# A change to a kernel

A Trainium2 kernel in raw Bass for eight cores. Each change is traced through the code before it is run; then its result is given, and at the end why.

## The inputs

From the reference program:

~~~python
kernel_name = 'mk_recurrent_d1_jaxref_1024_c9f6b4'
~~~

The reference program's inputs, by name, type and shape, before any split over the cores:

~~~text
L0_attn_x: float32 [8, 2048, 1024]
L0_attn_Wq: float32 [1024, 1024]
L0_attn_Wk: float32 [1024, 1024]
L0_attn_Wv: float32 [1024, 1024]
L0_attn_Wg: float32 [1024, 1024]
L0_attn_Wo_r: float32 [1024, 1024]
L0_attn_a_r: float32 [1024]
L0_attn_b_r: float32 [1024]
L0_attn_Wqkv: float32 [3072, 1024]
L0_attn_Wo_o: float32 [1024, 1024]
L0_attn_a_o: float32 [1024]
L0_attn_b_o: float32 [1024]
L0_ffn_w_gate: float32 [4096, 1024]
L0_ffn_w_up: float32 [4096, 1024]
L0_ffn_w_down: float32 [1024, 4096]
~~~

## The kernel

This version passes the check below. Parts that the changes do not touch are left out, as marked.

~~~python
import math
import contextlib
import numpy as np
import ml_dtypes
import concourse.bass as bass
import concourse.mybir as mybir
from concourse.bass_utils import run_bass_kernel_spmd
F32 = mybir.dt.float32
BF16 = mybir.dt.bfloat16
F16 = mybir.dt.float16
AX = mybir.AxisListType.X
ALU = mybir.AluOpType
ACT = mybir.ActivationFunctionType
N, D, NT, ND = 2048, 1024, 16, 8
HR, HO, HP, INNER = 8, 16, 8, 4096
# ... lines 16 to 23 left out
class Ch:
# ... lines 25 to 27 left out
    def inc(self, inst, k=1):
        inst.then_inc(self.h, k)
        self.n += k
        return self.n
class Builder:
# ... lines 33 to 63 left out
    def build(self):
        nc = self.nc
        with contextlib.ExitStack() as es:
            E = es.enter_context
# ... lines 68 to 72 left out
            self.c1536 = E(nc.sbuf_tensor("c1536", [128, 1], F32))
# ... lines 74 to 145 left out
class Prep:
    RING, LOADS = 40, 8
    def __init__(self, bld, es):
        nc = bld.nc
        self.bld = bld
        E = es.enter_context
        sb = lambda n, s, dt=F32: E(nc.sbuf_tensor("p_" + n, s, dt))
        sem = lambda n: E(nc.semaphore("p_" + n))
# ... lines 154 to 164 left out
        self.st = [sem(f"st{i}") for i in range(4)]
        self.as_s, self.tot_s, self.pm_s, self.sc_s = sem("as"), sem("tot"), sem("pm"), sem("sc")
        self.lt_s, self.tq, self.tp, self.ev = sem("lt"), sem("tq"), sem("tp"), sem("ev")
        self.dv = Ch(es, nc, "p_dv")
# ... lines 169 to 210 left out
    def dve_scale(self, ve, name):
# ... lines 212 to 214 left out
        ve.reduce_sum(out=self.tot[:, c:c + 1], in_=self.asum[:, b:b + cnt],
                      axis=AX).then_inc(self.tot_s)
        ve.wait_ge(self.pm_s, c + 1)
        self.dv.inc(ve.tensor_scalar(out=self.bld.wsc[:, c:c + 1], in0=self.pm[:, c:c + 1],
                                     scalar1=1.0 / (cnt * 128 * D), scalar2=1e-5,
                                     op0=ALU.mult, op1=ALU.max))
        ve.wait_ge(self.dv.h, self.dv.n)
        ve.tensor_scalar_mul(out=self.thr[:, c:c + 1], in0=self.bld.wsc[:, c:c + 1], scalar1=0.5)
        self.dv.inc(ve.tensor_scalar_mul(out=self.thr[:, 16 + c:17 + c],
                                         in0=self.bld.wsc[:, c:c + 1], scalar1=-0.5))
# ... lines 225 to 232 left out
        ve.tensor_scalar(out=self.lt[j % 3][:], in0=self.w[j % self.RING][:],
                         scalar1=self.thr[:, 16 + c:17 + c], scalar2=None,
                         op0=ALU.is_lt).then_inc(self.lt_s)
# ... lines 236 to 265 left out
class Bit:
    def bit_init(self, bld, es, pre):
        nc = bld.nc
        self.bld, self.nc, self.pre = bld, nc, pre
        E = es.enter_context
        sb = lambda n, s, dt=F32: E(nc.sbuf_tensor(pre + n, s, dt))
        sem = lambda n: E(nc.semaphore(pre + n))
        self.sb, self.sem = sb, sem
        self.hs = sb("hs", [128, 2, NT])
        self.mx = sb("mx", [128, NT])
        self.mn = sb("mn", [128, NT])
# ... lines 277 to 283 left out
        self.stA = sb("stA", [128, NT])
        self.stB = sb("stB", [128, NT])
# ... lines 286 to 291 left out
        self.qz, self.tq, self.tev = sem("qz"), sem("tq"), sem("tev")
# ... lines 293 to 295 left out
        self.mvs, self.ivs, self.us, self.th, self.sq = (
            sem("mvs"), sem("ivs"), sem("us"), sem("th"), sem("sq"))
        self.pl = Ch(es, nc, pre + "pl")
        self.dv = Ch(es, nc, pre + "dv")
    def dvw(self, ve, inst):
        self.dv.inc(inst)
        ve.wait_ge(self.dv.h, self.dv.n)
    def plw(self, ge, inst):
        self.pl.inc(inst)
        ge.wait_ge(self.pl.h, self.pl.n)
# ... lines 306 to 312 left out
        self.dvw(ve, ve.tensor_copy(out=gm[:, 0:2], in_=self.pS[0][:, 0:2]))
        self.dvw(ve, ve.scalar_tensor_tensor(out=gm[:, 2:3], in0=mean, scalar=mean, in1=gm[:, 1:2],
                                             op0=ALU.mult, op1=ALU.subtract))
        ve.tensor_scalar(out=gm[:, 3:4], in0=gm[:, 2:3], scalar1=-1.0, scalar2=1e-5,
                         op0=ALU.mult, op1=ALU.add).then_inc(self.gv)
        ve.tensor_scalar_mul(out=gm[:, 4:5], in0=mean, scalar1=-1.0)
        self.dvw(ve, ve.tensor_scalar(out=self.mt1[:], in0=self.mn[:], scalar1=mean, scalar2=-1.0,
                                      op0=ALU.subtract, op1=ALU.mult))
        self.dvw(ve, ve.scalar_tensor_tensor(out=self.mm_[:], in0=self.mx[:], scalar=mean,
                                             in1=self.mt1[:], op0=ALU.subtract, op1=ALU.max))
        ve.wait_ge(self.gpw, k)
        self.dvw(ve, ve.tensor_scalar_max(out=self.mc[:], in0=self.mm_[:], scalar1=self.gp[:, 2:3]))
        self.dvw(ve, ve.reciprocal(out=self.rec[:], in_=self.mc[:]))
        self.dvw(ve, ve.tensor_scalar_mul(out=self.stA[:], in0=self.rec[:], scalar1=127.0))
        ve.tensor_scalar(out=self.stB[:], in0=self.stA[:], scalar1=gm[:, 4:5], scalar2=1536.0,
                         op0=ALU.mult, op1=ALU.add).then_inc(self.ab)
        self.dvw(ve, ve.tensor_scalar(out=r_out, in0=self.mc[:], scalar1=self.gp[:, 1:2],
                                      scalar2=cw, op0=ALU.mult, op1=ALU.mult))
    def pool_stat(self, ge, k):
        ge.wait_ge(self.gv, k)
        self.plw(ge, ge.tensor_tensor(out=self.gp[:, 0:1], in0=self.gm[:, 3:4],
                                      in1=self.half[:, 0:1], op=ALU.pow))
        ge.tensor_tensor(out=self.gp[:, 1:2], in0=self.gm[:, 3:4],
                         in1=self.half[:, 1:2], op=ALU.pow)
        ge.tensor_scalar(out=self.gp[:, 2:3], in0=self.gp[:, 0:1], scalar1=1e-5, scalar2=None,
                         op0=ALU.mult).then_inc(self.gpw)
# ... lines 339 to 341 left out
        self.plw(ge, ge.tensor_tensor(out=self.iv[s][:, 0:1], in0=self.mv[s][:, 1:2],
                                      in1=self.half[:, 0:1], op=ALU.pow))
        self.plw(ge, ge.tensor_scalar(out=self.iv[s][:, 1:2], in0=self.iv[s][:, 0:1],
                                      scalar1=math.sqrt(1024.0 / 1023.0), scalar2=1e-6,
                                      op0=ALU.mult, op1=ALU.add))
        ge.tensor_tensor(out=self.iv[s][:, 2:3], in0=self.iv[s][:, 1:2],
                         in1=self.half[:, 2:3], op=ALU.pow).then_inc(self.ivs)
class Ret(Bit):
    UNITS = [(ncc, mt) for ncc in (3, 2, 1, 0) for mt in range(4 * ncc + 4)]
    def __init__(self, bld, es):
        self.bit_init(bld, es, "r_")
        nc, sb, sem = self.nc, self.sb, self.sem
        E = es.enter_context
# ... lines 355 to 360 left out
        self.qs = [sb(f"qs{i}", [128, N], BF16) for i in range(2)]
        self.ks = [sb(f"ks{i}", [128, N], BF16) for i in range(2)]
        self.pp = [sb(f"pp{i}", [128, 512], BF16) for i in range(6)]
        self.xs = [sb(f"xs{i}", [128, D]) for i in range(3)]
        self.yq = [sb(f"yq{i}", [128, D], F16) for i in range(3)]
# ... lines 366 to 378 left out
        self.pS = [E(nc.psum_tensor(f"r_pS{i}", [128, 1024], F32)) for i in range(2)]
        self.pV = [E(nc.psum_tensor(f"r_pV{i}", [128, 512], F32)) for i in range(2)]
# ... lines 381 to 391 left out
        self.qk, self.qe, self.ke = sem("qk"), sem("qe"), sem("ke")
# ... lines 393 to 410 left out
        sy.dma_start(out=self.xs[k % 3][:], in_=src[i * 128:(i + 1) * 128, :]).then_inc(
            self.xl[k % 3], 16)
# ... lines 413 to 417 left out
        sy.dma_start(out=dst[:].rearrange("p i a c -> p i (a c)"),
                     in_=self.bld.tiles(name, 0, 8)).then_inc(sem, 16)
# ... lines 420 to 466 left out
    def pe_t(self, te, k, i):
        te.wait_ge(self.qz, k + 1)
        if i >= 2:
            te.wait_ge(self.tev, k - 1)
        pt = self.pV[i % 2][:].bitcast(F16)
        for j in range(8):
            ins = te.transpose(pt[:, j * 128:(j + 1) * 128],
                               self.yq[k % 3][:, j * 128:(j + 1) * 128], self.bld.id16[:])
        ins.then_inc(self.tq)
# ... lines 476 to 569 left out
    def act_q(self, se, k, src, i):
        if k >= 3:
            se.wait_ge(self.tq, k - 2)
        se.activation(out=self.yq[k % 3][:], in_=src, func=ACT.Identity,
                      scale=self.stA[:, i:i + 1], bias=self.stB[:, i:i + 1]).then_inc(self.qz)
# ... lines 575 to 621 left out
        se.activation(out=self.jk[0][:], in_=self.vy[:, i, :], func=ACT.Identity,
                      accum_out=self.hs[:, 0, i:i + 1])
        se.activation(out=self.jk[1][:], in_=self.vy[:, i, :], func=ACT.Square,
                      accum_out=self.hs[:, 1, i:i + 1]).then_inc(self.sq)
    def act_qe(self, se, h, c):
        se.wait_ge(self.qk, 8 * h + 2 * c + 1)
        se.activation(out=self.qs[h % 2][:, c * 512:(c + 1) * 512], in_=self.pJ[0][:],
                      func=ACT.Identity).then_inc(self.qe)
# ... lines 630 to 641 left out
    def u_buf(self, i):
        return self.qs[i % 2][:].bitcast(F32)
    def dve_moments(self, ve, s, src):
        ve.bn_stats(out=self.bst[s][:, 0, :], in_=src[:, 0:512])
# ... lines 646 to 656 left out
    def dve_tev(self, ve, k, i, out):
        ve.wait_ge(self.tq, k + 1)
        ve.tensor_scalar_add(out=out, in0=self.pV[i % 2][:].bitcast(F16).rearrange(
            "p (a c) -> p a c", a=8), scalar1=-1536.0).then_inc(self.tev)
# ... lines 661 to 668 left out
    def dve_ke(self, ve, h, c):
        ve.wait_ge(self.qk, 8 * h + 2 * c + 2)
        ve.tensor_copy(out=self.ks[h % 2][:, c * 512:(c + 1) * 512],
                       in_=self.pJ[1][:]).then_inc(self.ke)
    def dve_yd(self, ve, m):
# ... lines 674 to 676 left out
        ve.tensor_tensor(
# ... lines 678 to 680 left out
            op=ALU.mult).then_inc(self.yd)
# ... lines 682 to 701 left out
    def dve(self, ve):
# ... lines 703 to 715 left out
        ve.tensor_reduce(out=self.t2[:, 0:2], in_=self.hs[:], axis=AX, op=ALU.add).then_inc(self.hst)
# ... lines 717 to 725 left out
        for u in range(HR * self.nU):
            h, i = divmod(u, self.nU)
            ncc, mt = self.UNITS[i]
            if not self.on_act[i]:
# ... lines 730 to 735 left out
                if mt >= 4 * ncc:
                    ve.tensor_tensor(out=dst, in0=src, in1=self.cm[:, 0:512 - lo],
                                     op=ALU.mult).then_inc(self.pd)
# ... lines 739 to 746 left out
        for i in range(NT + 2):
            if i < NT:
                if i >= 2:
                    ve.wait_ge(self.ivs, i - 1)
# ... lines 751 to 755 left out
            if i >= 2:
                j = i - 2
                y = self.vy[:, j, :]
                ve.wait_ge(self.th, j + 1)
                ve.tensor_tensor(out=y, in0=self.tt_[j % 2][:], in1=self.gs[:, j, :],
                                 op=ALU.mult).then_inc(self.pr)
# ... lines 762 to 764 left out
        ve.wait_ge(self.dv.h, self.dv.n)
        ve.wait_ge(self.sq, 2 * NT)
        ve.tensor_reduce(out=self.t2[:, 0:2], in_=self.hs[:], axis=AX, op=ALU.add).then_inc(self.hst)
        self.dve_stat(ve, 2, self.cw[:, 1:2], self.so[:])
        self.dve_tev(ve, NT, 0, self.yqT[0][:])
        for i in range(NT):
# ... lines 771 to 777 left out
            ve.scalar_tensor_tensor(out=self.xs[k % 3][:], in0=self.pS[i % 2][:],
                                    scalar=self.so[:, i:i + 1], in1=self.xs[k % 3][:],
                                    op0=ALU.mult, op1=ALU.add).then_inc(self.e2)
    def dve_u(self, ve, i):
        s = i % 2
        ve.wait_ge(self.ivs, i + 1)
        if i >= 2:
            ve.wait_ge(self.th, i - 1)
# ... lines 786 to 788 left out
        ve.scalar_tensor_tensor(out=self.u_buf(i), in0=self.u_buf(i), scalar=self.iv[s][:, 2:3],
                                in1=self.bR[:], op0=ALU.mult, op1=ALU.add).then_inc(self.us)
class Ffn:
    H = NT // 2
    def __init__(self, bld, es):
        nc = bld.nc
        self.bld = bld
        E = es.enter_context
# ... lines 797 to 813 left out
        self.pS = [E(nc.psum_tensor(f"f_pS{i}", [128, 1024], F32)) for i in range(3)]
# ... lines 815 to 818 left out
        self.rs = sem("rs")
        self.qz, self.tp, self.te = sem("qz"), sem("tp"), sem("te")
# ... lines 821 to 824 left out
    def dvw(self, ve, inst):
        self.dv.inc(inst)
        ve.wait_ge(self.dv.h, self.dv.n)
    def done(self, eng):
        for s in range(3):
            eng.wait_ge(self.gst[s], 16 * ((NT + 2 - s) // 3))
# ... lines 831 to 850 left out
    def sp(self, sy):
        for i in range(NT):
            if i >= 3:
                sy.wait_ge(self.qz, i - 2)
# ... lines 855 to 873 left out
    def pe_t(self, te, k):
        te.wait_ge(self.qz, k + 1)
        if k >= 2:
            te.wait_ge(self.te, k - 1)
        for j in range(8):
            cols = slice(j * 128, (j + 1) * 128)
            ins = te.transpose(self.pT[k % 2][:, cols], self.q16[k % 3][:, cols], self.bld.id16[:])
        ins.then_inc(self.tp)
# ... lines 882 to 931 left out
    def act_q(self, se, k, src, scale):
        if k >= 3:
            se.wait_ge(self.tp, k - 2)
        se.activation(out=self.q16[k % 3][:], in_=src, func=ACT.Identity, scale=scale,
                      bias=self.bld.c1536[:]).then_inc(self.qz)
    def act(self, se):
        se.wait_ge(self.rs, 1)
# ... lines 939 to 941 left out
        for half in range(2):
            for n in range(64 * half, 64 * half + 64):
# ... lines 944 to 947 left out
                se.activation(out=self.gt[n % 3][:], in_=self.pS[n % 3][:, 0:512], func=ACT.Silu,
                              scale=self.rg[:, t:t + 1]).then_inc(self.fg)
            se.wait_ge(self.s2, half + 1)
            for i in range(self.H + 1):
# ... lines 952 to 956 left out
                if i >= 1:
# ... lines 958 to 960 left out
                    se.activation(out=self.xs[(t - 1) % 3][:], in_=self.pS[(i - 1) % 3][:],
                                  func=ACT.Silu, scale=self.r2[:, i - 1:i]).then_inc(self.dg)
# ... lines 963 to 966 left out
    def dve(self, ve):
# ... lines 968 to 970 left out
        ve.tensor_scalar_mul(out=self.ru[:], in0=self.bld.xfr[:], scalar1=w("wup")).then_inc(self.rs)
        ve.wait_ge(self.rs, 1)
        for i in range(NT):
            self.dve_te(ve, i, self.xqT[:, :, i * 128:(i + 1) * 128])
        for half in range(2):
            for n in range(64 * half, 64 * half + 65):
                ic, i = divmod(n - 64 * half, self.H)
                t = half * self.H + i
                if ic < 8:
                    ve.wait_ge(self.fg, n + 1)
                    ve.scalar_tensor_tensor(out=self.gu[:, i, ic * 512:(ic + 1) * 512],
                                            in0=self.pS[n % 3][:, 512:1024],
                                            scalar=self.ru[:, t:t + 1], in1=self.gt[n % 3][:],
                                            op0=ALU.mult, op1=ALU.mult).then_inc(self.fu)
# ... lines 985 to 990 left out
            ve.wait_ge(self.dv.h, self.dv.n)
# ... lines 992 to 1004 left out
class Ode(Bit):
    def __init__(self, bld, es):
        self.bit_init(bld, es, "o_")
        nc, sb, sem = self.nc, self.sb, self.sem
        E = es.enter_context
# ... lines 1010 to 1019 left out
        self.rbc = sb("rbc", [128, N])
        self.yq = [sb(f"yq{i}", [128, D], F16) for i in range(3)]
        self.zt = [sb(f"zt{i}", [128, D]) for i in range(2)]
        self.ac = [sb(f"ac{i}", [128, D]) for i in range(2)]
# ... lines 1024 to 1029 stand in the diff
        self.sd = sb("sd", [128, NT])
        self.ex = sb("ex", [128, 4])
        self.idf = sb("idf", [128, 128])
        self.lb = sb("lb", [128, 128])
        self.hon = sb("hon", [128, 2])
# ... lines 1035 to 1040 stand in the diff
        self.rden = [sb(f"rden{i}", [128, 4]) for i in range(2)]
        self.pS = [E(nc.psum_tensor(f"o_pS{i}", [128, 1024], F32)) for i in range(2)]
        self.pV = [E(nc.psum_tensor(f"o_pV{i}", [128, 512], F32)) for i in range(2)]
# ... lines 1044 to 1046 left out
        self.pj_s, self.pjf = sem("pj"), sem("pjf")
# ... lines 1048 to 1055 left out
        self.rd, self.rbm, self.rb = sem("rd"), sem("rbm"), sem("rb")
        self.fo, self.gg = sem("fo"), sem("gg")
# ... lines 1058 to 1062 left out
        self.pzl = [sem("pzl0"), sem("pzl1")]
# ... lines 1064 to 1076 stand in the diff
    def x_ring(self, i):
        return self.qs[i % 2][:].bitcast(F32)
    def u_buf(self, i):
        return self.uu[:, (i % 2) * D:(i % 2 + 1) * D]
    def sp(self, sy):
# ... lines 1082 to 1084 left out
        sy.dma_start(out=self.aO[:], in_=bld.prm_d[:, 2 * D:3 * D]).then_inc(self.cst, 16)
        sy.dma_start(out=self.bO[:], in_=bld.prm_d[:, 3 * D:4 * D]).then_inc(self.cst, 16)
# ... lines 1087 to 1090 left out
        self.sp_b(sy, -1)
# ... lines 1092 to 1098 stand in the diff
                sy.dma_start(out=self.qx[b][64:128, :], in_=self.qs[b][0:64, :]).then_inc(self.dup[b], 16)
                sy.dma_start(out=self.qx[b][0:64, :], in_=self.qs[b][64:128, :]).then_inc(self.dup[b], 16)
                sy.dma_start(out=kx(64), in_=od(self.ks[b][0:64, :], 1)).then_inc(self.dup[b], 16)
                sy.dma_start(out=kx(0), in_=od(self.ks[b][64:128, :], 0)).then_inc(self.dup[b], 16)
# ... lines 1103 to 1152 left out
    def sp_b(self, sy, st):
        bld = self.bld
# ... lines 1155 to 1161 stand in the diff
            for s in range(2):
# ... lines 1163 to 1180 left out
    def pe(self, te):
        te.wait_ge(self.cst, 80)
        te.wait_ge(self.dcst, 1)
        for st in range(8):
# ... lines 1185 to 1194 stand in the diff
                               self.yq[k % 3][:, j * 128:(j + 1) * 128], self.bld.id16[:])
        ins.then_inc(self.tq)
    def pe_proj(self, te, L, kind, c, s):
        hp, b = L % HP, L % 2
        gg = 13 * L + self.gpos(hp, kind, c)
        bank = self.pJ[gg % 2]
        if s == 0:
            if gg >= 2:
                te.wait_ge(self.pjf, gg - 1)
            te.wait_ge(self.wl[b], 48 * (L // 2 + 1))
        if kind != "v":
            ins = te.matmul(bank[:], self.wq[b][:, "qk".index(kind), s, :],
                            self.hqT[:, s, c * 512:(c + 1) * 512], start=(s == 0), stop=(s == 7))
        else:
            t, half = divmod(s, 2)
            tt = 4 * c + t
            for dt in range(4 * half, 4 * half + 4):
                ins = te.matmul(bank[:, t * 128:(t + 1) * 128],
                                self.hqT[:, dt, tt * 128:(tt + 1) * 128],
                                self.wq[b][:, 2, dt, :], start=(dt == 0), stop=(dt == 7))
# ... lines 1215 to 1231 stand in the diff
                            self.uu[:, tt * 128:(tt + 1) * 128], start=True, stop=True)
# ... lines 1233 to 1248 stand in the diff
        h01, r1 = divmod(r0, 32)
        ncc, r = divmod(r1, 8)
        L, b = st * HP + hp, (st * HP + hp) % 2
# ... lines 1252 to 1271 left out
    def pe_av(self, te, st, n):
# ... lines 1273 to 1275 left out
        r = r1 % 8
# ... lines 1277 to 1283 stand in the diff
            for t in range(4):
                ins = te.matmul(self.pV[m % 2][:, t * 65:(t + 1) * 65],
# ... lines 1286 to 1290 left out
    @staticmethod
    def steps(i):
        return range(min(96, i * 8 // 5), min(96, (i + 1) * 8 // 5))
# ... lines 1294 to 1299 stand in the diff
            else:
# ... lines 1301 to 1303 left out
            if hp < 7:
                for s in self.steps(i):
                    g, s8 = divmod(s, 8)
                    self.pe_proj(te, st * HP + hp + 1, "qkv"[g // 4], g % 4, s8)
# ... lines 1308 to 1319 stand in the diff
                for dt in range(ND):
                    ins = te.matmul(self.pS[i % 2][:, oc * 512:(oc + 1) * 512],
                                    self.hqT[:, dt, i * 128:(i + 1) * 128],
                                    self.wo[:, 4 * oc:4 * oc + 4, dt, :],
# ... lines 1324 to 1330 stand in the diff
        for st in range(8):
# ... lines 1332 to 1351 stand in the diff
            hp, r0 = divmod(n, 64)
# ... lines 1353 to 1373 stand in the diff
                if st == -1:
# ... lines 1375 to 1377 left out
                    se.activation(out=self.jk[2][:], in_=self.za[i % 4][:], func=ACT.Identity,
# ... lines 1379 to 1381 left out
                if e0 + i >= 1:
# ... lines 1383 to 1395 stand in the diff
                se.activation(out=self.jk[0][:], in_=self.hy[:, j, :], func=ACT.Square,
# ... lines 1397 to 1406 left out
    def pool_b(self, ge, st):
        e0 = (st + 1) * 16
        if st == 7:
            for i in range(NT):
                ge.wait_ge(self.gg, i + 1)
                ge.wait_ge(self.xl[i % 2], 16 * (i // 2 + 1))
# ... lines 1413 to 1427 stand in the diff
            ge.wait_ge(self.pzl[s], 32 * (self.RO[st] * 8 + t // 2 + 1))
            ac, za = self.ac[s][:], self.zt[s][:]
            if st % 4 == 1:
                ge.tensor_tensor(out=ac, in0=za, in1=ac, op=ALU.subtract).then_inc(self.pa)
            elif st % 4 == 2:
                self.plw(ge, ge.tensor_tensor(out=ac, in0=za, in1=ac, op=ALU.add))
                ge.tensor_tensor(out=ac, in0=za, in1=ac, op=ALU.add).then_inc(self.pa)
            else:
                self.plw(ge, ge.tensor_tensor(out=ac, in0=za, in1=ac, op=ALU.add))
                ge.tensor_scalar(out=ac, in0=ac, scalar1=1.0 / 3.0, scalar2=None,
                                 op0=ALU.mult).then_inc(self.pa)
    def dve(self, ve):
# ... lines 1440 to 1445 left out
        wqkv, woo = (bld.wsc[:, WCOL[w]:WCOL[w] + 1] for w in ("wqkv", "woo"))
# ... lines 1447 to 1452 stand in the diff
        ve.tensor_copy(out=self.t2[:, 2:3], in_=self.cw[:, 0:1]).then_inc(self.dcst)
        self.dve_b(ve, -1)
        for st in range(8):
# ... lines 1456 to 1467 stand in the diff
        gg = 13 * L + self.gpos(hp, kind, c)
        ps = self.pJ[gg % 2]
        ve.wait_ge(self.pj_s, gg + 1)
        if kind == "v":
            ve.tensor_tensor(
                out=self.vv[b][:, 4 * c:4 * c + 4, :].rearrange(
                    "p t (g c) -> p t g c", g=2)[:, :, :, 0:64],
                in0=ps[:].rearrange("p (t g c) -> p t g c", t=4, g=2),
                in1=self.rq[:, 4 * c:4 * c + 4].unsqueeze(2).unsqueeze(3).broadcast_to(
                    [128, 4, 2, 64]),
                op=ALU.mult).then_inc(self.pjf)
        else:
            dst = self.qs[b] if kind == "q" else self.ks[b]
            cs = slice(c * 512, (c + 1) * 512)
            ve.tensor_tensor(out=dst[:, cs], in0=ps[:], in1=self.rbc[:, cs],
# ... lines 1483 to 1499 stand in the diff
        L = st * HP
        ve.wait_ge(self.sq, 16 * (st + 1))
# ... lines 1502 to 1524 stand in the diff
        h = 2 * hp + h01
        pt = self.pV[m % 2][:, 0:260].rearrange("p (a c) -> p a c", c=65)
        rd = self.rden[m % 2]
        ve.wait_ge(self.av, 8 * m + 8)
        self.dvw(ve, ve.reciprocal(out=rd[:].unsqueeze(2), in_=pt[:, :, 64:65]))
        ve.tensor_tensor(out=self.hy[:, 4 * ncc:4 * ncc + 4, h * 64:(h + 1) * 64],
                         in0=pt[:, :, 0:64], in1=rd[:].unsqueeze(2).broadcast_to([128, 4, 64]),
                         op=ALU.mult).then_inc(self.yn_s)
# ... lines 1533 to 1541 left out
    def dve_a(self, ve, st):
        for n in range(512):
# ... lines 1544 to 1546 left out
            if hp < 7:
                L = st * HP + hp + 1
                for s in self.steps(i):
                    g, s8 = divmod(s, 8)
                    if s8 == 7:
                        self.dve_pjf(ve, L, "qkv"[g // 4], g % 4)
                        if g == 7:
                            self.dve_bound(ve, L)
                if i == 62:
                    self.dve_negc(ve, L)
        self.dve_yn(ve, st, st * 64 + 63)
# ... lines 1558 to 1564 stand in the diff
            ve.tensor_reduce(out=self.mn[:], in_=self.ymn[:], axis=AX, op=ALU.min)
            self.dvw(ve, ve.bn_aggr(out=self.t2[:, 2:4],
                                    in_=self.ybn[:].rearrange("p a b -> p (a b)")))
            self.dvw(ve, ve.scalar_tensor_tensor(out=self.gm[:, 5:6], in0=self.t2[:, 2:3],
                                                 scalar=self.t2[:, 2:3], in1=self.t2[:, 3:4],
                                                 op0=ALU.mult, op1=ALU.add))
            self.dvw(ve, ve.tensor_scalar_mul(out=self.t2[:, 0:1], in0=self.t2[:, 2:3],
                                              scalar1=2.0 ** 14))
            ve.tensor_scalar_mul(out=self.t2[:, 1:2], in0=self.gm[:, 5:6],
# ... lines 1574 to 1602 stand in the diff
        k = 4 * st + i // 4
        if k >= 1:
            ve.wait_ge(self.zs[i % 4], 16 * k)
        if slot == 3:
            add = self.ac[s]
            ve.wait_ge(self.acl[s], 16 * (self.LO[st] * 8 + i // 2 + 1))
# ... lines 1609 to 1614 stand in the diff
                                accum_out=self.s1[:, i:i + 1]).then_inc(self.e2)
        if st == 7:
            ve.wait_ge(self.zl[s], 16 * (self.ZO[st] * 8 + i // 2 + 1))
            ve.wait_ge(self.e2, st * 16 + i + 1)
            ve.tensor_tensor(out=za[:], in0=za[:], in1=self.zt[s][:], op=ALU.mult).then_inc(self.gg)
    def dve_moments(self, ve, st, p):
        e0 = (st + 1) * 16
        c = slice(2 * p, 2 * p + 2)
        ve.wait_ge(self.zsq, e0 + 2 * p + 2)
# ... lines 1624 to 1627 left out
        ve.tensor_scalar(out=self.var[:, c], in0=self.mm_[:, c], scalar1=1.0 / (D - 1),
                         scalar2=0.0, op0=ALU.mult, op1=ALU.max).then_inc(self.mvs)
    def dve_u(self, ve, st, i):
        e = (st + 1) * 16 + i
# ... lines 1632 to 1642 stand in the diff
    gpy = np.empty((128, 128), np.float64)
# ... lines 1644 to 1690 left out
~~~

## The check

Each version is built for the chip and then run in the instruction-level simulator with its race detector on. The run must end, and the outputs must be finite and agree with the reference within bounds. A version can fail by a data race, a semaphore race, a deadlock, NaN or inf, wrong values, a read of memory that it has not written, or a refusal by the build. The simulator fills memory that was never written with NaN and refuses most reads of bytes that still belong to an earlier tile.

## Change 1, to the kernel above

~~~diff
--- before.py
+++ after.py
@@ -1024,6 +1024,8 @@
         self.za = [sb(f"za{i}", [128, D]) for i in range(4)]
         self.uu = sb("uu", [128, 2 * D])
         self.jk = [self.pp[2], self.pp[3], self.kx[0]]
+        self.fx = [self.qx[0][:, 0:D], self.qx[0][:, D:2 * D]]
+        self.fy2 = [self.qx[1][:, 0:D // 2], self.qx[1][:, D:D + D // 2]]
         self.s1, self.s2, self.mu, self.var, self.inv = (
             sb(n, [128, NT]) for n in ("s1", "s2", "mu", "var", "inv"))
         self.t1 = sb("t1", [128, NT])
@@ -1035,6 +1037,8 @@
         self.cw = sb("cw", [128, 4])
         self.negc = [sb(f"negc{i}", [128, 2]) for i in range(2)]
         self.mqk = sb("mqk", [128, 4])
+        self.mqa = sb("mqa", [128, 2, 4])
+        self.m1536 = sb("m1536", [128, 1])
         self.ymx = sb("ymx", [128, NT, HP])
         self.ymn = sb("ymn", [128, NT, HP])
         self.ybn = sb("ybn", [128, 32, 6])
@@ -1064,13 +1068,28 @@
         self.pst = [sem("pst0"), sem("pst1")]
         self.zsq, self.rs = sem("zsq"), sem("rs")
         self.pa = sem("pa")
+        self.qzA, self.qzD = sem("qzA"), sem("qzD")
+        self.tevD, self.tevA = sem("tevD"), sem("tevA")
+        self.uD, self.un, self.uP = sem("uD"), sem("un"), sem("uP")
         self.acc_d = nc.dram_tensor("acc_h", [N, D], F32, kind="Internal").ap()
         self.zarg_d = nc.dram_tensor("zarg_h", [N, D], F32, kind="Internal").ap()
     @staticmethod
     def gpos(hp, kind, c):
         if hp == 0:
-            return c * 3 + "vqk".index(kind)
+            return 2 * c + "qk".index(kind) if kind != "v" else 8 + c + (c > 0)
         return {"q": 0, "k": 4, "v": 8}[kind] + c
+    @staticmethod
+    def gbound(hp):
+        return 9 if hp == 0 else 12
+    def quantized(self, eng, st, ph, i):
+        if ph == 1:
+            eng.wait_ge(self.qzA, 24 * st + 8 + i + 1)
+        elif i % 2:
+            eng.wait_ge(self.qzA, 24 * st + i // 2 + 1)
+        else:
+            eng.wait_ge(self.qzD, 8 * st + i // 2 + 1)
+    def taken(self, eng, st, ph, i):
+        eng.wait_ge((self.tevD, self.tevA)[i % 2], 16 * st + 8 * ph + i // 2 + 1)
     ZO = {0: 0, 1: 1, 2: 2, 4: 3, 5: 4, 6: 5, 7: 6}
     LO = {3: 0, 7: 1}
     RO = {1: 0, 2: 1, 3: 2, 5: 3, 6: 4, 7: 5}
@@ -1092,7 +1111,7 @@
         for st in range(8):
             for hp in range(HP):
                 L = st * HP + hp
-                sy.wait_ge(self.pjf, 13 * L + (12 if hp == 0 else 8))
+                sy.wait_ge(self.pjf, 13 * L + 8)
                 b = L % 2
                 od = lambda t, o: t.rearrange("p (a two c) -> p a two c", two=2, c=128)[:, :, o, :]
                 kx = lambda lo: self.kx[b][lo:lo + 64, :].rearrange("p (a c) -> p a c", c=128)
@@ -1155,7 +1174,7 @@
         if st == -1:
             for i in range(NT):
                 if i >= 4:
-                    sy.wait_ge(self.us, i - 3)
+                    sy.wait_ge((self.uD, self.un)[i % 2], (i - 4) // 2 + 1)
                 self.sp_b_load(sy, st, i)
             return
         if st in self.RO:
@@ -1185,10 +1204,11 @@
             self.pe_c(te, st)
             self.pe_a(te, st)
             self.pe_b(te, st)
-    def pe_t(self, te, k, i):
-        te.wait_ge(self.qz, k + 1)
+    def pe_t(self, te, st, ph, i):
+        k = st * 32 + ph * 16 + i
+        self.quantized(te, st, ph, i)
         if i >= 2:
-            te.wait_ge(self.tev, k - 1)
+            self.taken(te, st, ph, i - 2)
         pt = self.pV[i % 2][:].bitcast(F16)
         for j in range(8):
             ins = te.transpose(pt[:, j * 128:(j + 1) * 128],
@@ -1215,17 +1235,16 @@
         if s == 7:
             ins.then_inc(self.pj_s)
     def pe_bound(self, te, L):
-        gg = 13 * L + 12
+        gg = 13 * L + self.gbound(L % HP)
         te.wait_ge(self.lb_s, L + 1)
         te.wait_ge(self.pjf, gg - 1)
         te.matmul(self.pJ[gg % 2][:, 0:2], self.lb[:], self.hon[:],
                   start=True, stop=True).then_inc(self.pj_s)
     def pe_c(self, te, st):
         L = st * HP
-        k0 = st * 32
         self.pe_stat(te, 2 * st + 1)
         for i in range(4):
-            self.pe_t(te, k0 + i, i)
+            self.pe_t(te, st, 0, i)
         te.wait_ge(self.rd, st + 1)
         for tt in range(NT):
             ins = te.matmul(self.pS[tt // 8][:, (tt % 8) * 128:(tt % 8 + 1) * 128], self.bld.one[:],
@@ -1233,16 +1252,19 @@
             if tt % 8 == 7:
                 ins.then_inc(self.rbm)
         for c in range(4):
-            te.wait_ge(self.tev, k0 + 4 * c + 4)
-            for s in range(8):
-                self.pe_proj(te, L, "v", c, s)
             if c < 3:
                 for i in range(4 * c + 4, 4 * c + 8):
-                    self.pe_t(te, k0 + i, i)
+                    self.pe_t(te, st, 0, i)
+            self.taken(te, st, 0, 4 * c + 2)
+            self.taken(te, st, 0, 4 * c + 3)
             for kind in "qk":
                 for s in range(8):
                     self.pe_proj(te, L, kind, c, s)
-        self.pe_bound(te, L)
+        for c in range(3):
+            for s in range(8):
+                self.pe_proj(te, L, "v", c, s)
+            if c == 0:
+                self.pe_bound(te, L)
     def pe_qk(self, te, st, n):
         u = st * 512 + n
         hp, r0 = divmod(n, 64)
@@ -1277,7 +1299,7 @@
         m = u // 8
         L, b = st * HP + hp, (st * HP + hp) % 2
         if r0 == 0:
-            te.wait_ge(self.pjf, 13 * L + 12)
+            te.wait_ge(self.pjf, 13 * L + (13 if hp == 0 else 12))
         if r == 0 and m >= 2:
             te.wait_ge(self.yn_s, m - 1)
         for j in range(2):
@@ -1294,6 +1316,8 @@
     def pe_a(self, te, st):
         self.pe_qk(te, st, 0)
         self.pe_qk(te, st, 1)
+        for s in range(8):
+            self.pe_proj(te, st * HP, "v", 3, s)
         for n in range(512):
             if n + 2 < 512:
                 self.pe_qk(te, st, n + 2)
@@ -1308,12 +1332,11 @@
                 if i == 62:
                     self.pe_bound(te, st * HP + hp + 1)
     def pe_b(self, te, st):
-        k0 = st * 32 + 16
         self.pe_stat(te, 2 * st + 2)
         for i in range(3):
-            self.pe_t(te, k0 + i, i)
+            self.pe_t(te, st, 1, i)
         for i in range(NT):
-            te.wait_ge(self.tev, k0 + i + 1)
+            self.taken(te, st, 1, i)
             if i >= 2:
                 te.wait_ge(self.e2, st * 16 + i - 1)
             for oc in range(2):
@@ -1324,7 +1347,7 @@
                                     start=(dt == 0), stop=(dt == ND - 1))
             ins.then_inc(self.mm)
             if i + 3 < NT:
-                self.pe_t(te, k0 + i + 3, i + 3)
+                self.pe_t(te, st, 1, i + 3)
     def act(self, se):
         se.wait_ge(self.dcst, 1)
         self.act_b(se, -1)
@@ -1332,20 +1355,33 @@
             self.act_c(se, st)
             self.act_a(se, st)
             self.act_b(se, st)
-    def act_q(self, se, k, i):
+    def act_q(self, se, st, ph, i):
+        k = st * 32 + ph * 16 + i
         if k >= 3:
             se.wait_ge(self.tq, k - 2)
         se.activation(out=self.yq[k % 3][:], in_=self.hy[:, i, :], func=ACT.Identity,
-                      scale=self.stA[:, i:i + 1], bias=self.stB[:, i:i + 1]).then_inc(self.qz)
+                      scale=self.stA[:, i:i + 1], bias=self.stB[:, i:i + 1]).then_inc(self.qzA)
+    def act_tev(self, se, st, ph, i):
+        se.wait_ge(self.tq, st * 32 + ph * 16 + i + 1)
+        se.activation(out=self.hqT[:, :, i * 128:(i + 1) * 128],
+                      in_=self.pV[i % 2][:].bitcast(F16).rearrange("p (a c) -> p a c", a=8),
+                      func=ACT.Identity, bias=self.m1536[:]).then_inc(self.tevA)
     def act_c(self, se, st):
         se.wait_ge(self.ab, 2 * st + 1)
-        for i in range(NT):
-            self.act_q(se, st * 32 + i, i)
-            if i == 3:
-                for j in range(2):
-                    se.wait_ge(self.rbm, 2 * st + j + 1)
-                    se.activation(out=self.rbc[:, j * 1024:(j + 1) * 1024], in_=self.pS[j][:],
-                                  func=ACT.Identity).then_inc(self.rb)
+        self.act_q(se, st, 0, 1)
+        self.act_q(se, st, 0, 3)
+        self.act_tev(se, st, 0, 1)
+        self.act_q(se, st, 0, 5)
+        self.act_tev(se, st, 0, 3)
+        for j in range(2):
+            se.wait_ge(self.rbm, 2 * st + j + 1)
+            se.activation(out=self.rbc[:, j * 1024:(j + 1) * 1024], in_=self.pS[j][:],
+                          func=ACT.Identity).then_inc(self.rb)
+        for i in range(7, NT + 4, 2):
+            if i < NT:
+                self.act_q(se, st, 0, i)
+            if i - 2 < NT:
+                self.act_tev(se, st, 0, i - 2)
     def act_a(self, se, st):
         for n in range(512):
             u = st * 512 + n
@@ -1353,21 +1389,24 @@
             h01 = r0 // 32
             L, b = st * HP + hp, (st * HP + hp) % 2
             if r0 == 0:
-                se.wait_ge(self.pjf, 13 * L + 13)
+                se.wait_ge(self.pjf, 13 * L + self.gbound(hp) + 1)
             ins = se.activation(out=self.pp[u % 4][:], in_=self.pS[u % 2][:], func=ACT.Exp,
                                 scale=0.125, bias=self.negc[b][:, h01:h01 + 1])
             ins._wait_ge(self.s_rdy, u + 1)
             ins.then_inc(self.p_rdy)
     def act_b(self, se, st):
-        k0 = st * 32 + 16
         e0 = (st + 1) * 16
         if st >= 0:
             se.wait_ge(self.ab, 2 * st + 2)
-            for i in range(5):
-                self.act_q(se, k0 + i, i)
-        for i in range(NT + 4):
+            for i in range(4):
+                self.act_q(se, st, 1, i)
+            self.act_tev(se, st, 1, 1)
+            self.act_q(se, st, 1, 4)
+        for i in range(NT + 5):
             if st >= 0 and i + 5 < NT:
-                self.act_q(se, k0 + i + 5, i + 5)
+                self.act_q(se, st, 1, i + 5)
+            if st >= 0 and i % 2 == 0 and i + 3 < NT:
+                self.act_tev(se, st, 1, i + 3)
             if st == 7:
                 continue
             if i < NT:
@@ -1383,13 +1422,13 @@
                     se.wait_ge(self.zsq, e0 + i)
                 se.activation(out=self.jk[1][:], in_=self.za[i % 4][:], func=ACT.Square,
                               accum_out=self.s2[:, i:i + 1]).then_inc(self.zsq)
-            if 3 <= i < NT + 3:
-                j = i - 3
-                se.wait_ge(self.us, e0 + j + 1)
+            if 4 <= i < NT + 4:
+                j = i - 4
+                se.wait_ge((self.uD, self.uP)[j % 2], (e0 + j) // 2 + 1)
                 se.activation(out=self.hy[:, j, :], in_=self.u_buf(j), func=ACT.Tanh,
                               accum_out=self.hs[:, 0, j:j + 1]).then_inc(self.th)
-            if i >= 4:
-                j = i - 4
+            if i >= 5:
+                j = i - 5
                 se.wait_ge(self.th, e0 + j + 1)
                 if e0 + j >= 1:
                     se.wait_ge(self.sq, e0 + j)
@@ -1413,15 +1452,25 @@
                 ge.tensor_tensor(out=self.za[i % 4][:], in0=self.za[i % 4][:], in1=self.x_ring(i),
                                  op=ALU.add).then_inc(self.fo)
             return
-        for p in range(NT // 2):
-            c = slice(2 * p, 2 * p + 2)
-            ge.wait_ge(self.mvs, e0 // 2 + p + 1)
-            self.plw(ge, ge.tensor_tensor(out=self.sd[:, c], in0=self.var[:, c],
-                                          in1=self.ex[:, 0:2], op=ALU.pow))
-            self.plw(ge, ge.tensor_scalar(out=self.t1[:, c], in0=self.sd[:, c], scalar1=1.0,
-                                          scalar2=1e-6, op0=ALU.mult, op1=ALU.add))
-            ge.tensor_tensor(out=self.inv[:, c], in0=self.t1[:, c],
-                             in1=self.ex[:, 2:4], op=ALU.pow).then_inc(self.ivs)
+        for p in range(NT // 2 + 1):
+            if p < NT // 2:
+                self.pool_pair(ge, e0 // 2, p)
+            if p >= 1:
+                i = 2 * p - 1
+                ge.wait_ge(self.un, e0 // 2 + p)
+                self.plw(ge, ge.tensor_tensor(out=self.u_buf(i), in0=self.u_buf(i), in1=self.aO[:],
+                                              op=ALU.mult))
+                ge.tensor_tensor(out=self.u_buf(i), in0=self.u_buf(i), in1=self.bO[:],
+                                 op=ALU.add).then_inc(self.uP)
+    def pool_pair(self, ge, n0, p):
+        c = slice(2 * p, 2 * p + 2)
+        ge.wait_ge(self.mvs, n0 + p + 1)
+        self.plw(ge, ge.tensor_tensor(out=self.sd[:, c], in0=self.var[:, c],
+                                      in1=self.ex[:, 0:2], op=ALU.pow))
+        self.plw(ge, ge.tensor_scalar(out=self.t1[:, c], in0=self.sd[:, c], scalar1=1.0,
+                                      scalar2=1e-6, op0=ALU.mult, op1=ALU.add))
+        ge.tensor_tensor(out=self.inv[:, c], in0=self.t1[:, c],
+                         in1=self.ex[:, 2:4], op=ALU.pow).then_inc(self.ivs)
     def pool_acc(self, ge, st):
         for t in range(NT):
             s = t % 2
@@ -1447,6 +1496,7 @@
         ve.tensor_scalar_mul(out=self.cw[:, 0:1], in0=wqkv, scalar1=1.0 / 127.0)
         ve.tensor_scalar_mul(out=self.cw[:, 1:2], in0=woo, scalar1=0.25 / 127.0)
         ve.tensor_scalar_mul(out=self.cw[:, 3:4], in0=woo, scalar1=0.25 / 127.0 / 3.0)
+        ve.memset(self.m1536[:], -1536.0)
         ve.memset(self.ex[:, 0:2], 0.5)
         ve.memset(self.ex[:, 2:4], -1.0)
         self.dvw(ve, ve.tensor_scalar_mul(out=self.cw[:, 2:3], in0=woo, scalar1=0.5 / 127.0))
@@ -1456,12 +1506,17 @@
             self.dve_c(ve, st)
             self.dve_a(ve, st)
             self.dve_b(ve, st)
-    def dve_tev(self, ve, k, i, out):
-        ve.wait_ge(self.tq, k + 1)
-        ve.tensor_scalar_add(out=out, in0=self.pV[i % 2][:].bitcast(F16).rearrange(
-            "p (a c) -> p a c", a=8), scalar1=-1536.0).then_inc(self.tev)
-    def dve_ctev(self, ve, st, i):
-        self.dve_tev(ve, st * 32 + i, i, self.hqT[:, :, i * 128:(i + 1) * 128])
+    def dve_tev(self, ve, st, ph, i):
+        ve.wait_ge(self.tq, st * 32 + ph * 16 + i + 1)
+        ve.tensor_scalar_add(out=self.hqT[:, :, i * 128:(i + 1) * 128],
+                             in0=self.pV[i % 2][:].bitcast(F16).rearrange("p (a c) -> p a c", a=8),
+                             scalar1=-1536.0).then_inc(self.tevD)
+    def dve_q(self, ve, st, i):
+        k = st * 32 + i
+        if k >= 3:
+            ve.wait_ge(self.tq, k - 2)
+        ve.tensor_scalar(out=self.yq[k % 3][:], in0=self.hy[:, i, :], scalar1=self.stA[:, i:i + 1],
+                         scalar2=self.stB[:, i:i + 1], op0=ALU.mult, op1=ALU.add).then_inc(self.qzD)
     def dve_pjf(self, ve, L, kind, c):
         hp, b = L % HP, L % 2
         st = L // HP
@@ -1483,17 +1538,19 @@
                              op=ALU.mult).then_inc(self.pjf)
     def dve_bound(self, ve, L):
         b = L % 2
-        ve.wait_ge(self.pjf, 13 * L + 12 if L % HP == 0 else 13 * L + 8)
+        ve.wait_ge(self.pjf, 13 * L + 8)
         ve.tensor_reduce(out=self.mqk[:, 0:1], in_=self.qs[b][:], axis=AX, op=ALU.max,
                          apply_absolute_value=True)
         self.dvw(ve, ve.tensor_reduce(out=self.mqk[:, 1:2], in_=self.ks[b][:], axis=AX, op=ALU.max,
                                       apply_absolute_value=True))
+        self.dve_lb(ve)
+    def dve_lb(self, ve):
         self.dvw(ve, ve.tensor_mul(out=self.mqk[:, 2:3], in0=self.mqk[:, 0:1],
                                    in1=self.mqk[:, 1:2]))
         ve.tensor_scalar_mul(out=self.lb[:], in0=self.bld.one[:],
                              scalar1=self.mqk[:, 2:3]).then_inc(self.lb_s)
     def dve_negc(self, ve, L):
-        gg = 13 * L + 12
+        gg = 13 * L + self.gbound(L % HP)
         ve.wait_ge(self.pj_s, gg + 1)
         ve.tensor_copy(out=self.negc[L % 2][:], in_=self.pJ[gg % 2][:, 0:2]).then_inc(self.pjf)
     def dve_c(self, ve, st):
@@ -1502,23 +1559,36 @@
         ve.tensor_reduce(out=self.t2[:, 0:2], in_=self.hs[:], axis=AX,
                          op=ALU.add).then_inc(self.hst)
         self.dve_stat(ve, 2 * st + 1, self.cw[:, 0:1], self.rq[:])
+        self.dve_q(ve, st, 0)
+        self.dve_q(ve, st, 2)
         ve.tensor_tensor(out=self.uu[:].rearrange("p (t c) -> p t c", c=128),
                          in0=self.idf[:].unsqueeze(1).broadcast_to([128, NT, 128]),
                          in1=self.rq[:].unsqueeze(2).broadcast_to([128, NT, 128]),
                          op=ALU.mult).then_inc(self.rd)
-        for i in range(4):
-            self.dve_ctev(ve, st, i)
+        for i in range(0, 8, 2):
+            self.dve_tev(ve, st, 0, i)
+            self.dve_q(ve, st, i + 4)
         for c in range(4):
-            self.dve_pjf(ve, L, "v", c)
-            if c < 3:
-                for i in range(4 * c + 4, 4 * c + 8):
-                    self.dve_ctev(ve, st, i)
             if c == 0:
                 ve.wait_ge(self.rb, 2 * st + 2)
-            self.dve_pjf(ve, L, "q", c)
-            self.dve_pjf(ve, L, "k", c)
-        self.dve_bound(ve, L)
+            for j, kind in enumerate("qk"):
+                self.dve_pjf(ve, L, kind, c)
+            for j, t in enumerate((self.qs[0], self.ks[0])):
+                ve.wait_ge(self.pjf, 13 * L + 2 * c + j + 1)
+                self.dv.inc(ve.tensor_reduce(out=self.mqa[:, j, c:c + 1],
+                                             in_=t[:, c * 512:(c + 1) * 512], axis=AX, op=ALU.max,
+                                             apply_absolute_value=True))
+            for i in {0: (8, 10), 1: (12, 14)}.get(c, ()):
+                self.dve_tev(ve, st, 0, i)
+                if i + 4 < NT:
+                    self.dve_q(ve, st, i + 4)
+        ve.wait_ge(self.dv.h, self.dv.n)
+        self.dvw(ve, ve.tensor_reduce(out=self.mqk[:, 0:2], in_=self.mqa[:], axis=AX, op=ALU.max))
+        self.dve_lb(ve)
+        self.dve_pjf(ve, L, "v", 0)
         self.dve_negc(ve, L)
+        for c in range(1, 4):
+            self.dve_pjf(ve, L, "v", c)
     def dve_yn(self, ve, st, m):
         hp, r = divmod(m % 64, 8)
         h01, ncc = divmod(r, 4)
@@ -1558,7 +1628,6 @@
     def dve_b(self, ve, st):
         slot = st % 4
         e0 = (st + 1) * 16
-        k0 = st * 32 + 16
         if st >= 0:
             ve.wait_ge(self.dv.h, self.dv.n)
             ve.tensor_reduce(out=self.mx[:], in_=self.ymx[:], axis=AX, op=ALU.max)
@@ -1574,29 +1643,39 @@
                                  scalar1=2.0 ** 14).then_inc(self.hst)
             c = (1, 1, 2, 3)[slot]
             self.dve_stat(ve, 2 * st + 2, self.cw[:, c:c + 1], self.so[:])
-            for i in range(3):
-                self.dve_btev(ve, k0, i)
+            self.dve_tev(ve, st, 1, 0)
+            self.dve_tev(ve, st, 1, 2)
         for i in range(NT + 5):
             if st >= 0 and i < NT:
                 self.dve_e2(ve, st, i)
-            if st >= 0 and i + 3 < NT:
-                self.dve_btev(ve, k0, i + 3)
+            if st >= 0 and i % 2 == 1 and i + 3 < NT:
+                self.dve_tev(ve, st, 1, i + 3)
             if st == 7:
                 continue
             if i % 2 == 0 and 2 <= i <= NT:
                 self.dve_moments(ve, st, i // 2 - 1)
             if 3 <= i < NT + 3:
                 self.dve_u(ve, st, i - 3)
-            if i >= 5:
-                j = i - 5
-                ve.wait_ge(self.th, e0 + j + 1)
-                ve.tensor_reduce(out=self.mx[:, j:j + 1], in_=self.hy[:, j, :], axis=AX, op=ALU.max)
-                ve.tensor_reduce(out=self.mn[:, j:j + 1], in_=self.hy[:, j, :], axis=AX,
-                                 op=ALU.min).then_inc(self.rs)
+            if i >= 6 and i % 2 == 0:
+                self.dve_range(ve, e0, i - 6)
         if st < 7:
-            ve.wait_ge(self.rs, e0 + NT)
-    def dve_btev(self, ve, k0, i):
-        self.dve_tev(ve, k0 + i, i, self.hqT[:, :, i * 128:(i + 1) * 128])
+            ve.wait_ge(self.rs, (e0 + NT) // 2)
+    def dve_range(self, ve, e0, j):
+        ve.wait_ge(self.th, e0 + j + 2)
+        h = self.hy[:, j:j + 2, :]
+        two = lambda x: x.rearrange("p (t c) -> p t c", t=2)
+        ops = (ALU.max, ALU.min)
+        for f, op in zip(self.fx, ops):
+            self.dv.inc(ve.tensor_tensor(out=two(f), in0=h[:, :, 0:512], in1=h[:, :, 512:1024], op=op))
+        for f, g, op in zip(self.fx, self.fy2, ops):
+            ve.wait_ge(self.dv.h, self.dv.n - 1)
+            self.dv.inc(ve.tensor_tensor(out=two(g), in0=two(f)[:, :, 0:256],
+                                         in1=two(f)[:, :, 256:512], op=op))
+        ve.wait_ge(self.dv.h, self.dv.n - 1)
+        ve.tensor_reduce(out=self.mx[:, j:j + 2], in_=two(self.fy2[0]), axis=AX, op=ALU.max)
+        ve.wait_ge(self.dv.h, self.dv.n)
+        ve.tensor_reduce(out=self.mn[:, j:j + 2], in_=two(self.fy2[1]), axis=AX,
+                         op=ALU.min).then_inc(self.rs)
     def dve_e2(self, ve, st, i):
         s, slot = i % 2, st % 4
         za = self.za[i % 4]
@@ -1609,6 +1688,8 @@
         else:
             add = self.zt[s]
             ve.wait_ge(self.zl[s], 16 * (self.ZO[st] * 8 + i // 2 + 1))
+        if i >= 4 and i % 2 and st < 7:
+            ve.wait_ge(self.un, ((st + 1) * 16 + i - 4) // 2 + 1)
         ve.wait_ge(self.mm, st * 16 + i + 1)
         ve.scalar_tensor_tensor(out=za[:], in0=self.pS[s][:], scalar=self.so[:, i:i + 1],
                                 in1=add[:], op0=ALU.mult, op1=ALU.add,
@@ -1632,11 +1713,17 @@
         z = self.za[i % 4]
         if e >= 2:
             ve.wait_ge(self.th, e - 1)
+        if i % 2:
+            ve.wait_ge(self.ivs, e // 2 + 1)
+            ve.tensor_scalar(out=self.u_buf(i), in0=z[:], scalar1=self.mu[:, i:i + 1],
+                             scalar2=self.inv[:, i:i + 1], op0=ALU.subtract,
+                             op1=ALU.mult).then_inc(self.un)
+            return
         self.dvw(ve, ve.scalar_tensor_tensor(out=self.u_buf(i), in0=z[:], scalar=self.mu[:, i:i + 1],
                                              in1=self.aO[:], op0=ALU.subtract, op1=ALU.mult))
         ve.wait_ge(self.ivs, e // 2 + 1)
         ve.scalar_tensor_tensor(out=self.u_buf(i), in0=self.u_buf(i), scalar=self.inv[:, i:i + 1],
-                                in1=self.bO[:], op0=ALU.mult, op1=ALU.add).then_inc(self.us)
+                                in1=self.bO[:], op0=ALU.mult, op1=ALU.add).then_inc(self.uD)
 def _host_consts():
     g64 = 1.0 - np.exp(np.linspace(math.log(1 / 32), math.log(1 / 512), HR))
     gpv = np.empty((128, 128), np.float64)
~~~

### Trace

**Step 1. Hunks in order.**
- `fx`, `fy2`: views of `qx[0]`, `qx[1]` as scratch. `mqa` and `m1536` are new, 36 B per partition.
- Seven new semaphores: `qzA/qzD`, `tevD/tevA`, `uD/un/uP`. `gpos` is reordered for hp 0, and `gbound` is 9 or 12.
- SP: dup waits for `pjf` 13L+8; the first z loads wait for `uD` or `un`.
- PE: `pe_t` and `pe_c` are reordered, v3 moves into `pe_a`, `pe_b` uses `taken`.
- ACT: quantizes odd tiles in phase 0 and all in phase 1, evacuates odd transposes, runs tanh one trip later.
- Pool: finishes odd `u_buf` tiles with `aO`, `bO`.
- DVE: `dve_q`, even evacuations, chunked bound, pairwise `dve_range`, split `dve_u`.

**Step 2. Counts of the split semaphores.** In phase 0 ACT quantizes 1,3,5 and then 7..15, 8 increments; phase 1 adds 4+1+11=16. So `qzA` grows 24 per stage, as `24 * st + 8 + i + 1` assumes. DVE quantizes 0,2, then 4,6,8,10, then 12,14: 8 on `qzD`. Evacuations: ACT phase 0 gives 1,3 and 5..15; phase 1 gives 1 and, for i=0..12 even, 3..15. DVE gives 0..6, 8,10,12,14, then in phase 1 0,2 and 4..14. Each is 8 per phase, matching `16 * st + 8 * ph + i // 2 + 1`.

**Step 3. Do DVE and ACT collide in PSUM or in `yq`?** Tile i uses `pV[i % 2]`, one 2 KiB bank, and parity also picks the engine, so DVE stays on `pV[0]` and ACT on `pV[1]`. PE rewrites a bank only after `taken(..., i - 2)`. At a phase start the guards are absent for i=0,1. Before phase 0, `pe_b` has taken tiles 14 and 15; before phase 1, `pe_stat` follows DVE's last `dve_yn`. The three `yq` slots are rewritten only after `tq >= k - 2`, meaning transposes through k-3 are complete; the Trainium skill's TensorE page says matmuls complete in program order.

**Step 4. Deadlock in phase 0?** PE does t0, t1, t2 (needs taken 0), t3 (ACT's q3 needs only t0). DVE's q4 needs t1, tev2 needs t2, q6 needs t3. The diagonal matmuls need `rd`, issued by DVE before tev0. ACT does q1,q3,tev1,q5,tev3, both `rbc` copies, q7 (t4), tev5. PE's t7 needs tev5 and q7; DVE's q10 needs t7, and only then does DVE wait for `rb`, already possible. In c=1, t8 and t9 precede q12, t11 precedes q14, and ACT q11 needs only t8. In c=2, t15 needs q15 (t12) and tev13 (t13). The order has no cycle.

**Step 5. The `pJ` ring at hp 0.** PE order is q0,k0..q3,k3 (0..7), v0 (8), bound (9), v1 (10), v2 (11), v3 (12). `8 + c + (c > 0)` gives 8,10,11,12, and DVE evacuates in that same order. Bound waits for `pjf` 13L+8, which is k3, and `lb_s`, issued before DVE blocks on v0. v2 waits 13L+10, so `negc` has left the bank. v3 waits 13L+11. DVE blocks on v3 while PE first runs `pe_qk` 0 and 1; their printed supplier, the dup DMAs, needs only 13L+8. Exp needs 13L+10 (`negc`), and AV for hp 0 needs 13L+13. Head 1 starts at 13L+13, the other bank. The body of `pe_qk` and the weight-reload waits are left out, so nothing is charged there.

**Step 6. Bound values.** `mqa[:, j, c]` takes the absolute maximum after `pjf >= 13 * L + 2 * c + j + 1`, which is exactly that evacuation. All eight cells are written, and `ve.wait_ge(self.dv.h, self.dv.n)` precedes the [128,2,4] reduction to [128,2]. Sound.

**Step 7. Who owns `qx` when `dve_range` writes it?** Earlier QK readers are ahead of the AV matmuls whose `av` DVE awaited. The next dup DMA into `qx` waits for `pjf` of the next stage, issued after `ve.wait_ge(self.rs, (e0 + NT) // 2)`. Within the function, with base X, the waits are X+1 (f0), X+2 (f1), X+3 (g0), X+4 (g1), each on the operand next read. Shapes are [128,2,512] and then [128,2,256]; the four views do not overlap. Rounding would depend on the dtypes of `hy` and `qx`, which are not printed. Trips i=6..20 even give j=0..14, 8 `rs` increments, matching 8(st+2).

**Step 8. Does the Pool tail cycle?** For p=1 Pool needs moments of pair 1 before finishing tile 1. DVE produces pair 1 in trip 4, then runs `dve_u(1)`, whose wait reaches no tile that is still pending. DVE trip 6 runs `dve_u(3)` and `dve_range(0)`, both needing tanh of tile 1: ACT does that in trip 5 after `uP`, which needs pair 1 only. In general `dve_u(i-3)` and the range need tanh of tile i-5, performed in ACT trip i-1, with the square of tile i-1 supplied by DVE's e2 in trip i-1. At the end Pool p=8 has no pair and finishes tile 15; ACT trip 19 does tanh 15, and DVE trip 20 reads it.

**Step 9. `za` and `u_buf` reuse.** Even tiles read `za` under `dvw`. Odd tiles read it once into `un`; e2 waits for `((st + 1) * 16 + i - 4) // 2 + 1`, exactly tile i-4, issued one trip before. The first loads use `(i - 4) // 2 + 1`, also that tile. `u_buf(i)` is rewritten after `th >= e - 1`, so tanh of i-2 has read it. Pool's second op follows `plw`. Pool's read of `aO`, `bO` is behind `un`; DVE itself uses `aO` for tile 0 earlier, though its own wait for the load is in left-out lines.

**Step 10. Phase 1.** PE t3 follows mm0 and needs taken 1, which ACT supplies before q4. ACT's trip 0 has q5 (needs t2) and tev3 (t3), neither needing e2 beyond what DVE issues. At trip 4, tev7 needs t7 after mm4, so e2(2); DVE reaches it in trip 2. ACT writes `hqT` behind `tq`, after PE's earlier readers.

**Step 11. Operand rules and first reads.** `dve_q` takes two fp32 [128,1] scalars; `stB` is written before the waited `r_out` op on the in-order engine. ACT reads fp16 from PSUM, legal for reads, with a bias set by a memset ahead of `dcst`. Pool's new operands are all SBUF.

**Step 12. Weighing.** No printed line yields a cycle, a missing edge or an unwritten read. The riskiest new access is the scratch in `qx`, closed by the `rs` wait before the next stage's `pjf`. The residual risk lies in unprinted weight waits and dtypes. The forecast is a pass.

Verdict before the run: it passes the check (chance of passing: 77 in 100).

### Result

The version passed the check. It also gave the right result on a Trainium2 chip.

## Why change 1 passed

A near version failed with a data race:

~~~text
RaceCondition: Single-core race (core 0)
WRITE(o_za1) without proper synchronization with prior op READ(o_za1) which is DVE instruction #1910, but this WRITE is only synchronized with DVE instructions through #1908.
Prior Instruction I-76913 : DVE TensorScalarPtr out=[dt.float32@o_uu_set+1024:[[2048, 128], [1, 1024]]] in=[dt.float32@o_za1_set:[[1024, 128], [1, 1024]], dt.float32@o_mu_set+1:[[16, 128], [1, 1]], dt.float32@o_inv_set+1:[[16, 128], [1, 1]]] op0=AluOpType.subtract reverse0=False op1=AluOpType.mult reverse1=False apply_transpose=False is_tensor_scalar_addr=False is_scalar_tensor_tensor=False is_tensor_tensor_scan=False negate_second_output=False  update:S[o_un]++1
[cut]
~~~

From that version to this one:

~~~diff
--- before.py
+++ after.py
@@ -1689,4 +1689,6 @@
             add = self.zt[s]
             ve.wait_ge(self.zl[s], 16 * (self.ZO[st] * 8 + i // 2 + 1))
+        if i >= 4 and i % 2 and st < 7:
+            ve.wait_ge(self.un, ((st + 1) * 16 + i - 4) // 2 + 1)
         ve.wait_ge(self.mm, st * 16 + i + 1)
         ve.scalar_tensor_tensor(out=za[:], in0=self.pS[s][:], scalar=self.so[:, i:i + 1],
~~~

The easiest place to break is the reuse of `za[i % 4]` on DVE. An even tile reads `za` inside `self.dvw(...)`, which waits for completion. An odd tile in `dve_u` now reads it in one `ve.tensor_scalar`, increments `un` and returns with no wait. It runs in trip j+3 for tile j, and `dve_e2` overwrites that slot in trip j+4.

The near version lacks only the two lines `if i >= 4 and i % 2 and st < 7:` and `ve.wait_ge(self.un, ...)`. Its message names the read exactly: `o_uu_set+1024` is the odd `u_buf`, `o_mu_set+1` is tile 1, and `update:S[o_un]++1` is that op. The write is not printed, but the two lines act only in `dve_e2` and with them the version passes; the next write of `za[1]` after tile 1's read is `dve_e2` for tile 5, in stage 0 if this is the first occurrence. DVE was known complete only through #1908, while the read is #1910.

With the lines, tile 5 in stage 0 waits for (16+5-4)//2+1 = 9, eight from the first batch plus tile 1. Tiles 1 and 3 need no such wait, since the previous batch ends on `rs`, which follows `th`, `uP` and `un`.

The deciding rule is the check's: with the write on DVE as well, the race detector does not accept DVE's issue order as ordering one operation's write after an earlier operation's read. Whether the near version would go wrong on a chip was not run.

The trace in hindsight. Step 9 decided it: it found that odd tiles lack `dvw` and closed this with the `un` wait, "exactly tile i-4", issued one trip earlier; the recount agrees. Step 12 then ranked the `qx` scratch as riskiest, while the near version's run shows `za` one wait from failing.



Step 5 rests on an unprinted `pe_qk` body, step 7's earlier QK readers on the same, and step 9's first use of `aO` on left-out load waits. The pass settles these, and the rounding doubt of step 7, for the tested inputs.

To carry over. When an operation that waited for its own completion is replaced by one that only increments a semaphore, find the next write to each buffer it reads, on the same engine too, and check that a wait on that count, or another wait that follows from it as `rs` does here, or an explicit drain precedes it.
